# A change to a kernel

A Trainium2 kernel in Tile. Each change is traced through the code before it is run; then its result is given, and at the end why.

## The inputs

From the reference program:

~~~python
kernel_name = 'mk_adj_resnorm_d2_adj_512_022de6'
def setup_inputs(seed: int = 0):
    np.random.seed(seed)
    _w = jnp.asarray
    def _rec_inputs():
        import jax
        import jax.numpy as jnp
        _gk = jax.random.key(seed)
        x = -0.0002928 + 1 * jax.random.normal(jax.random.fold_in(_gk, 1), (32, 512, 512), jnp.float32)
        _w = (1.0 + jnp.arange(512, dtype=jnp.float32)) ** -0.5
        _w = _w / _w.mean()
        _pij = jnp.clip(0.03125 * _w[:, None] * _w[None, :], 0.0, 1.0)
        _a = jax.random.uniform(jax.random.fold_in(_gk, 2), (512, 512)) < _pij
        _a = jnp.logical_or(_a, jnp.eye(512, dtype=bool))
        _af = _a.astype(jnp.float32)
        adj = _af
        return x, adj
    x, adj = _rec_inputs()
    def _L0_gnn_setup():
        import jax, jax.numpy as jnp
        import numpy as np
        B, N, D = (4, 2048, 512)
        H, HD = (8, 64)
        key = jax.random.key(seed)
        ks = jax.random.split(key, 6)
        x = jax.random.normal(ks[0], (B, N, D), dtype=jnp.float32)
        adj = (jax.random.uniform(ks[1], (N, N)) < 0.1).astype(jnp.float32)
        adj = jnp.maximum(adj, jnp.eye(N, dtype=jnp.float32))
        s = 0.02
        Wq = jax.random.normal(ks[2], (D, H * HD), dtype=jnp.float32) * s
        Wk = jax.random.normal(ks[3], (D, H * HD), dtype=jnp.float32) * s
        Wv = jax.random.normal(ks[4], (D, H * HD), dtype=jnp.float32) * s
        bq = jnp.zeros((H * HD,), dtype=jnp.float32)
        bk = jnp.zeros((H * HD,), dtype=jnp.float32)
        bv = jnp.zeros((H * HD,), dtype=jnp.float32)
        return {'x': x, 'adj': adj, 'Wq': Wq, 'bq': bq, 'Wk': Wk, 'bk': bk, 'Wv': Wv, 'bv': bv}
    _L0_gnn_all = _L0_gnn_setup()
    _L0_gnn_in = {k: v for k, v in _L0_gnn_all.items() if k in ('Wq', 'bq', 'Wk', 'bk', 'Wv', 'bv', )}
    del _L0_gnn_all
    def _L1_gnn_setup():
        import jax, jax.numpy as jnp
        import numpy as np
        B, N, F_IN, F_OUT = (16, 2048, 512, 512)
        key = jax.random.key(seed)
        k1, k2, k3 = jax.random.split(key, 3)
        x = jax.random.normal(k1, (B, N, F_IN), dtype=jnp.float32)
        adj = jax.random.uniform(k2, (N, N), dtype=jnp.float32)
        bound = np.sqrt(6.0 / F_OUT)
        weight = jax.random.uniform(k3, (F_IN, F_OUT), dtype=jnp.float32, minval=-bound, maxval=bound)
        bias = jnp.zeros((F_OUT,), dtype=jnp.float32)
        return {'x': x, 'adj': adj, 'weight': weight, 'bias': bias}
    _L1_gnn_all = _L1_gnn_setup()
    _L1_gnn_in = {k: v for k, v in _L1_gnn_all.items() if k in ('weight', 'bias', )}
    del _L1_gnn_all
    return {
        "x": x,
        "adj": adj,
        "L0_gnn_Wq": _L0_gnn_in["Wq"],
        "L0_gnn_bq": _L0_gnn_in["bq"],
        "L0_gnn_Wk": _L0_gnn_in["Wk"],
        "L0_gnn_bk": _L0_gnn_in["bk"],
        "L0_gnn_Wv": _L0_gnn_in["Wv"],
        "L0_gnn_bv": _L0_gnn_in["bv"],
        "L1_gnn_weight": _L1_gnn_in["weight"],
        "L1_gnn_bias": _L1_gnn_in["bias"],
    }
~~~

## The kernel

This version passes the check below.

~~~python
from contextlib import ExitStack
import concourse.bass as bass
import concourse.tile as tile
from concourse import mybir
from concourse.bass import ts
from concourse.masks import make_identity
from concourse._compat import with_exitstack
F32 = mybir.dt.float32
I32 = mybir.dt.int32
U8 = mybir.dt.uint8
F32R = mybir.dt.float32r
AF = mybir.ActivationFunctionType
ALU = mybir.AluOpType
AX = mybir.AxisListType
P = 128
H = 8
HD = 64
EPS = 1e-5
MASKED = -1e9
FAR = 255.0
TINY = 1.1754943508222875e-38
CUT = 60.0
INV_LOW, INV_HIGH = 1e-25, 1e25
DEG_LOW, DEG_HIGH = 1e-12, 1e12
class InOrder:
    def __init__(self, tc, engine):
        self.tc, self.engine = tc, engine
    def __getattr__(self, name):
        op = getattr(self.engine, name)
        def pinned(*args, **kwargs):
            return self.tc.keep_in_program_order(op(*args, **kwargs))
        return pinned
@with_exitstack
def unshifted(
    ctx: ExitStack,
    tc: tile.TileContext,
    x: bass.AP,
    adj: bass.AP,
    Wq: bass.AP,
    bq: bass.AP,
    Wk: bass.AP,
    bk: bass.AP,
    Wv: bass.AP,
    bv: bass.AP,
    W1: bass.AP,
    b1: bass.AP,
    out: bass.AP,
):
    nc = tc.nc
    B, N, D = x.shape
    NT = N // P
    DT = D // P
    G = H // 2
    SCALE = 1.0 / HD**0.5
    tensor, vector, scalar, gpsimd = (InOrder(tc, e) for e in (nc.tensor, nc.vector, nc.scalar, nc.gpsimd))
    consts = ctx.enter_context(tc.tile_pool(name="consts", bufs=1))
    acts = ctx.enter_context(tc.tile_pool(name="acts", bufs=2))
    work = ctx.enter_context(tc.tile_pool(name="work", bufs=2))
    small = ctx.enter_context(tc.tile_pool(name="small", bufs=3))
    ps_mm = ctx.enter_context(tc.tile_pool(name="ps_mm", bufs=3, space=bass.MemoryType.PSUM))
    ps_sc = ctx.enter_context(tc.tile_pool(name="ps_sc", bufs=2, space=bass.MemoryType.PSUM))
    ps_av = ctx.enter_context(tc.tile_pool(name="ps_av", bufs=1, space=bass.MemoryType.PSUM))
    HALF = N // 2
    X = {}
    XT = consts.tile([P, 7, 2, HALF], F32, name="xT")
    def load_x(b, j):
        if b == 0 and j == 1:
            X[b, j] = work.tile([P, 8, DT, 32], F32, name="x1", tag="e", bufs=6)
        else:
            X[b, j] = acts.tile([P, 8, DT, 32], F32, name="x", bufs=1)
        for q in range(4):
            nc.sync.dma_start(
                X[b, j][32 * q : 32 * (q + 1)],
                x[b, ts(j, HALF), ts(q, P)].rearrange("(k s) (t r) -> s k t r", s=32, r=32),
            )
    def turn(b, j):
        vector.transpose(
            XT[:, 2 * j : 2 * j + 2].rearrange("p i u (k s) -> p (i u) k s", s=32),
            X.pop((b, j)).rearrange("p k t r -> p t k r"),
        )
        if j == 0 and b:
            load_x(b, 1)
    def combine(b, at):
        to, a, c = ((4, 2, 0), (5, 3, 4), (6, 3, 2), (2, 5, 1))[at]
        engine = gpsimd if b else vector
        engine.tensor_tensor(XT[:, to], XT[:, a], XT[:, c], ALU.subtract)
    R = {}
    def load_residual(b):
        if b < B - 2:
            t = acts.tile([P, NT, D], F32, name="xr", tag="zT", bufs=1)
            R[b] = [t[:, i, :] for i in range(NT)]
        elif b == B - 2:
            R[b] = [XT[:, i].rearrange("p u o -> p (u o)") for i in range(NT)]
        else:
            t = [acts.tile([P, 2, D], F32, name="xr2", tag="kq", bufs=5) for _ in range(2)]
            R[b] = [t[i // 2][:, i % 2, :] for i in range(NT)]
        for i in range(NT):
            nc.sync.dma_start(R[b][i], x[b, ts(i, P), :])
    def load_parts(w, name, engine):
        t = consts.tile([P, 7, 2, HALF], F32, name=name)
        for i in range(2):
            for q in range(4):
                engine.dma_start(
                    t[32 * q : 32 * (q + 1), 2 * i : 2 * i + 2].rearrange("r j u o -> r (j u) o"),
                    w[ts(q, P), ts(i, HALF)].rearrange("(t r) o -> r t o", r=32),
                )
        return t
    def weigh_part(t, engine, at):
        to, a, c, op = (
            (4, 2, 3, ALU.add), (5, 4, 0, ALU.subtract), (6, 0, 2, ALU.subtract), (2, 1, 5, ALU.subtract)
        )[at]
        engine.tensor_tensor(t[:, to], t[:, a], t[:, c], op)
    def weigh(t, engine):
        for at in range(4):
            weigh_part(t, engine, at)
    def load_row(v, name, engine):
        t = consts.tile([P, v.shape[0]], F32, name=name)
        engine.dma_start(t, bass.AP(tensor=v.tensor, offset=v.offset, ap=[[0, P], [1, v.shape[0]]]))
        return t
    def load_column(v, name):
        t = consts.tile([P, DT], F32, name=name)
        nc.sync.dma_start(t, v.rearrange("(t p) -> p t", p=P))
        return t
    load_x(0, 0)
    load_x(0, 1)
    wv = load_parts(Wv, "wv", nc.scalar)
    bv_r = load_row(bv, "bv_r", nc.scalar)
    bk_c = load_column(bk, "bk_c")
    bq_c = load_column(bq, "bq_c")
    wk = load_parts(Wk, "wk", nc.sync)
    wq = load_parts(Wq, "wq", nc.sync)
    adj_sb = acts.tile([P, NT, N], F32, name="yT")
    nc.sync.dma_start(adj_sb, adj.rearrange("(t p) o -> p t o", p=P))
    w1 = consts.tile([P, 7, 2, HALF], F32, name="w1")
    for i in range(2):
        nc.sync.dma_start(
            w1[:, 2 * i : 2 * i + 2].rearrange("p j u o -> p (j u) o"),
            W1[:, ts(i, HALF)].rearrange("(t p) o -> p t o", p=P),
        )
    b1_r = load_row(b1, "b1_r", nc.sync)
    ident = consts.tile([P, P], F32, name="ident")
    make_identity(nc, ident)
    minus_half = consts.tile([P, NT], F32, name="minus_half")
    gpsimd.memset(minus_half, -0.5)
    half = consts.tile([P, NT], F32, name="half")
    gpsimd.memset(half, 0.5)
    sel = consts.tile([P, 2, 32], F32, name="sel")
    gpsimd.memset(sel, 0.0)
    for c in range(2):
        gpsimd.memset(sel[:, c, c : c + 1], 1.0)
    FINE = consts.tile([P, B], F32, name="fine")
    maskT = consts.tile([P, NT, N], U8, name="maskT")
    adjT = consts.tile([P, NT, N], F32R, name="adjT")
    dis = consts.tile([P, NT], F32, name="dis")
    lost = consts.tile([P, NT], F32, name="lost")
    def adjacency(m):
        p = ps_mm.tile([P, N], F32, name="mm")
        for n in range(NT):
            tensor.transpose(p[:, ts(n, P)], adj_sb[:, n, ts(m, P)], ident)
        vector.tensor_scalar(maskT[:, m, :], p, 0.0, FAR, op0=ALU.is_equal, op1=ALU.mult)
        vector.tensor_copy(adjT[:, m, :], p)
        off = work.tile([P, N], F32, name="off", tag="e", bufs=6)
        vector.tensor_tensor(off, p, adjT[:, m, :], ALU.not_equal)
        vector.tensor_reduce(lost[:, m : m + 1], off, AX.X, ALU.add)
    deg = consts.tile([P, NT], F32, name="deg")
    rdeg = consts.tile([P, NT], F32, name="rdeg")
    eps2 = consts.tile([P, NT], F32, name="eps2")
    plain = consts.tile([P, NT], F32, name="plain")
    def degrees():
        vector.tensor_reduce(deg, adj_sb, AX.X, ALU.add)
        safe = consts.tile([P, NT], F32, name="safe")
        vector.tensor_scalar(safe, deg, DEG_LOW, None, op0=ALU.max)
        gpsimd.tensor_tensor(dis, safe, minus_half, ALU.pow)
        gpsimd.tensor_tensor(rdeg, safe, half, ALU.pow)
        vector.tensor_scalar(eps2, safe, EPS, None, op0=ALU.mult)
        vector.tensor_scalar(plain, deg, DEG_LOW, None, op0=ALU.is_gt)
        vector.scalar_tensor_tensor(plain, deg, DEG_HIGH, plain, op0=ALU.is_lt, op1=ALU.mult)
    KQ, V = {}, {}
    bias = consts.tile([P, 2, DT], F32, name="bias")
    step = consts.tile([P, 2, 2], F32, name="step")
    def biases():
        vector.tensor_copy(bias[:, 0], bk_c)
        vector.tensor_scalar(bias[:, 1], bq_c, SCALE, None, op0=ALU.mult)
        vector.tensor_sub(step, bias[:, :, 2:], bias[:, :, :2])
    def value_biases():
        vector.tensor_sub(bv_r[:, HALF:], bv_r[:, HALF:], bv_r[:, :HALF])
    def seven(multiply, first, middle, out):
        t = {}
        def piece(k, i, j):
            p = ps_mm.tile([P, 2, HALF], F32, name="mm")
            multiply(p, i, j)
            if k == 0:
                t["e1"] = work.tile([P, 2, HALF], F32, name="e1", bufs=1)
                first(t["e1"], p)
            elif k == 1:
                vector.tensor_add(out(0, 0), t["e1"], p)
            elif k == 2:
                t["u1"] = t["e1"]
                vector.tensor_add(t["u1"], t["e1"], p)
            elif k == 3:
                t["u2"] = work.tile([P, 2, HALF], F32, name="u2", bufs=1)
                middle(t["u2"], t["u1"], p)
            elif k == 4:
                vector.tensor_add(out(1, 1), t["u2"], p)
                vector.tensor_add(t["u1"], t["u1"], p)
            elif k == 5:
                vector.tensor_sub(out(1, 0), t["u2"], p)
            elif k == 6:
                vector.tensor_add(out(0, 1), t["u1"], p)
        order = [(0, 0), (1, 1), (5, 5), (6, 6), (4, 4), (3, 2), (2, 3)]
        return [(2.1, piece, (k, *args)) for k, args in enumerate(order)]
    def values_of(b):
        def multiply(p, i, j):
            for r in range(2):
                for u in range(2):
                    tensor.matmul(
                        p[:, r, :], XT[:, j, u, ts(r, P)], wv[:, i, u, :],
                        start=u == 0, stop=u == 1,
                    )
        def first(e1, p):
            V[b] = acts.tile([P, NT, D], F32, name="v")
            vector.tensor_add(e1, p, bv_r[:, None, :HALF].to_broadcast([P, 2, HALF]))
        def middle(u2, u1, p):
            vector.tensor_add(u2, u1, p)
            vector.tensor_add(u2, u2, bv_r[:, None, HALF:].to_broadcast([P, 2, HALF]))
        def out(i, j):
            return V[b][:, 2 * j : 2 * j + 2, ts(i, HALF)]
        return seven(multiply, first, middle, out)
    def keys_and_queries(b, r):
        def multiply(p, i, j):
            for c, w in enumerate((wk, wq)):
                for u in range(2):
                    tensor.matmul(
                        p[:, c, :], w[:, i, u, ts(r, P)], XT[:, j, u, :],
                        start=u == 0, stop=u == 1,
                    )
        def first(e1, p):
            for g in (r, r + 2):
                KQ[b, g] = acts.tile([P, 2, N], F32, name="kq", bufs=5)
            for c in range(2):
                scalar.activation(e1[:, c], p[:, c], AF.Identity, bias=bias[:, c, r : r + 1], scale=1.0)
        def middle(u2, u1, p):
            for c in range(2):
                vector.scalar_tensor_tensor(
                    u2[:, c], u1[:, c], step[:, c, r : r + 1], p[:, c], op0=ALU.add, op1=ALU.add
                )
        def out(i, j):
            return KQ[b, r + 2 * i][:, :, ts(j, HALF)]
        return seven(multiply, first, middle, out)
    def turns(b):
        return [(0, turn, (b, 0))], [(0, turn, (b, 1))] + [(0, combine, (b, k)) for k in range(4)]
    E, ACC, AV, SM, YT, HI, LO = {}, {}, {}, {}, {}, {}, {}
    def scores(s):
        b, g, jj = s
        E[s] = [work.tile([P, 2, N], F32, name="e", bufs=6) for _ in range(2)]
        for l in range(2):
            j = 2 * jj + l
            e = E[s][l]
            p = ps_sc.tile([P, 2, N], F32, name="sc")
            for k in range(2):
                r = slice(k * HD, (k + 1) * HD)
                tensor.matmul(p[:, k, :], KQ[b, g][r, 0, ts(j, P)], KQ[b, g][r, 1, :], start=True, stop=True)
            vector.scalar_tensor_tensor(
                e, p, CUT, maskT[:, j, None, :].to_broadcast([P, 2, N]), op0=ALU.min, op1=ALU.subtract
            )
            scalar.activation(e, e, AF.Exp)
    def accumulate(s):
        b, g, jj = s
        n = 2 * ORDER.index(g) + jj
        a = None
        if b == B - 1:
            if n in (2, 6, 7):
                a = XT[:, 0:2] if n == 7 else XT[:, 4:6]
                a = a.rearrange("p k u o -> p k (u o)")
            elif n == 3:
                a = acts.tile([P, 2, N], F32, name="acc3", tag="kq", bufs=5)
        if a is None and (jj == 0 or b == B - 1):
            a = work.tile([P, 2, N], F32, name="acc", bufs=2)
        if a is not None:
            ACC.setdefault((b, g), []).append(a)
            gpsimd.tensor_add(a, E[s][0], E[s][1])
        else:
            for l in range(2):
                gpsimd.tensor_add(ACC[b, g][0], ACC[b, g][0], E[s][l])
    def values(s):
        b, g, jj = s
        e = E.pop(s)
        if jj == 0:
            AV[b, g] = ps_av.tile([P, N], F32, name="av")
        av = AV[b, g]
        for l in range(2):
            j = 2 * jj + l
            for k in range(2):
                tensor.matmul(
                    av[k * HD : (k + 1) * HD, :], V[b][:, j, ts(2 * g + k, HD)], e[l][:, k, :],
                    start=j == 0, stop=j == NT - 1,
                )
        if jj == 0:
            return
        yb = work.tile([P, 4, NT, 32], F32, name="yb", bufs=1)
        vector.transpose(
            yb.rearrange("p l i s -> p i l s"), av.rearrange("p (i r l) -> p i l r", i=NT, l=4)
        )
        if g == ORDER[0]:
            YT[b] = acts.tile([P, NT, D], F32, name="yT")
        for q in range(4):
            nc.sync.dma_start(
                YT[b][:, :, (4 * g + q) * 32 : (4 * g + q + 1) * 32],
                yb[32 * q : 32 * (q + 1)],
            )
    def sums(b, c):
        p = ps_mm.tile([P, N], F32, name="mm")
        for q in range(4):
            parts = ACC[b, ORDER[2 * c + q // 2]]
            for k, a in enumerate(parts):
                tensor.matmul(
                    p[32 * q : 32 * (q + 1), :], sel[:, c, :], a[:, q % 2, :],
                    start=k == 0, stop=k == len(parts) - 1,
                )
        if c == 0:
            SM[b] = work.tile([P, N], F32, name="sT", bufs=1)
            if b < B - 1:
                scalar.copy(SM[b], p)
            else:
                vector.tensor_scalar(SM[b], p, 1e-36, None, op0=ALU.max)
        else:
            vector.scalar_tensor_tensor(SM[b], p, 1e-36, SM[b], op0=ALU.max, op1=ALU.add)
    def statistics(y, mv):
        st = small.tile([P, 6], F32, name="st")
        vector.bn_stats(st, y)
        vector.bn_aggr(mv, st)
    def roots(mv, eps):
        k = mv.shape[1]
        ve = small.tile([P, k], F32, name="ve")
        if eps is None:
            vector.tensor_scalar(ve, mv[:, :, 1], EPS, None, op0=ALU.add)
        else:
            vector.tensor_tensor(ve, mv[:, :, 1], eps, ALU.add)
        low = small.tile([P, k], F32, name="nmu")
        vector.tensor_scalar(low, mv[:, :, 0], -1.0, None, op0=ALU.mult)
        rstd = small.tile([P, k], F32, name="rstd")
        gpsimd.tensor_tensor(rstd, ve, minus_half[:, :k], ALU.pow)
        add = small.tile([P, k], F32, name="add")
        gpsimd.tensor_tensor(add, low, rstd, ALU.mult)
        return rstd, add
    def finish(b):
        t = {}
        def inverse(cs):
            sT = SM[b]
            p = ps_mm.tile([P, NT, 2, 2, 32], F32, name="mm")
            for i in range(NT):
                tensor.transpose(p[:, i].rearrange("p a k r -> p (a k r)"), sT[:, ts(i, P)], ident)
            if cs[0] == 0:
                t["inv"] = small.tile([P, NT, H], F32, name="inv")
            inv = t["inv"].rearrange("p i (a c k) -> p i a c k", a=2, c=2)
            for c in cs:
                vector.reciprocal(inv[:, :, :, c], p[:, :, :, :, c])
        def judge():
            inv = t["inv"].rearrange("p i h -> p (i h)")
            low = small.tile([P, NT * H], F32, name="low")
            vector.tensor_scalar(low, inv, INV_LOW, None, op0=ALU.is_gt)
            vector.scalar_tensor_tensor(low, inv, INV_HIGH, low, op0=ALU.is_lt, op1=ALU.mult)
            vector.tensor_reduce(FINE[:, b : b + 1], low, AX.X, ALU.add)
        def add(i):
            y = YT[b][:, i, :]
            vector.tensor_mul(
                y.rearrange("p (h d) -> p h d", h=H), y.rearrange("p (h d) -> p h d", h=H),
                t["inv"][:, i, :, None].to_broadcast([P, H, HD]),
            )
            gpsimd.tensor_add(y, y, R[b][i])
        def add_half(i, c):
            y = YT[b][:, i, :].rearrange("p (a c k d) -> p a c k d", a=2, c=2, k=2)
            r = R[b][i].rearrange("p (a c q) -> p a c q", a=2, c=2)
            inv = t["inv"][:, i, :].rearrange("p (a c k) -> p a c k", a=2, c=2)
            for a in range(2):
                vector.tensor_mul(
                    y[:, a, c], y[:, a, c], inv[:, a, c, :, None].to_broadcast([P, 2, HD])
                )
            to = y[:, :, c].rearrange("p a k d -> p a (k d)")
            gpsimd.tensor_add(to, to, r[:, :, c])
        def measure(i):
            if i == 0:
                t["mv"] = small.tile([P, NT, 2], F32, name="mv")
            statistics(YT[b][:, i, :], t["mv"][:, i, :])
        def root():
            t["rstd"], t["add"] = roots(t["mv"], None)
        def norm(i):
            if i == 0:
                if b < B - 1:
                    HI[b], LO[b] = (acts.tile([P, NT, D], F32R, name=k, bufs=1) for k in ("hi", "lo"))
                    LO[b] = [LO[b][:, k, :] for k in range(NT)]
                else:
                    HI[b] = acts.tile([P, NT, D], F32R, name="hi2", tag="v")
                    lo = [acts.tile([P, 2, D], F32R, name="lo2", tag="kq", bufs=5) for _ in range(2)]
                    LO[b] = [lo[k // 2][:, k % 2, :] for k in range(NT)]
            x1 = YT[b][:, i, :]
            scalar.activation(
                x1, x1, AF.Identity, bias=t["add"][:, i : i + 1], scale=t["rstd"][:, i : i + 1]
            )
            scalar.activation(HI[b][:, i, :], x1, AF.Copy, scale=dis[:, i : i + 1])
        def split(i):
            x1 = YT[b][:, i, :]
            vector.scalar_tensor_tensor(
                LO[b][i], x1, dis[:, i : i + 1], HI[b][:, i, :], op0=ALU.mult, op1=ALU.subtract
            )
            gpsimd.tensor_add(x1, x1, b1_r)
        def grow(i):
            x1 = YT[b][:, i, :]
            scalar.activation(x1, x1, AF.Copy, scale=rdeg[:, i : i + 1])
        def block(f):
            return [(0, f, (i,)) for i in range(NT)]
        return dict(
            early=[(0.6, inverse, ((0,),))] + [(0, add_half, (i, 0)) for i in range(NT)],
            late=[(0.6, inverse, ((1,),))] + [(0, add_half, (i, 1)) for i in range(NT)],
            inverse=[(0.6, inverse, ((0, 1),))], add=block(add), measure=block(measure), root=[(0, root, ())],
            judge=[(0, judge, ())], norm=block(norm), split=block(split), grow=block(grow),
        )
    def weave(side, main):
        out, done = [], 0
        for k, piece in enumerate(main):
            due = len(side) * (k + 1) // len(main)
            out += side[done:due] + [piece]
            done = due
        return out + side[done:]
    def convolve(b):
        t = {}
        last = b == B - 1
        def first(d):
            p = ps_mm.tile([P, N], F32, name="mm")
            for m in range(NT):
                tensor.matmul(p, HI[b][:, m, ts(d, P)], adjT[:, m, :], start=m == 0, stop=False)
                tensor.matmul(p, LO[b][m][:, ts(d, P)], adjT[:, m, :], start=False, stop=m == NT - 1)
            take(d, p, scalar.copy)
        def block(m):
            if m == 0:
                t["p"] = [ps_sc.tile([P, 2, N], F32, name="sc") for _ in range(2)]
            for d in range(DT):
                p = t["p"][d // 2][:, d % 2]
                tensor.matmul(p, HI[b][:, m, ts(d, P)], adjT[:, m, :], start=m == 0, stop=False)
                tensor.matmul(p, LO[b][m][:, ts(d, P)], adjT[:, m, :], start=False, stop=m == NT - 1)
        def unload(d):
            take(d, t["p"][d // 2][:, d % 2], vector.tensor_copy if d % 2 else scalar.copy)
        def take(d, p, copy):
            if d == 0:
                t["z"] = acts.tile([P, 4, 2, HALF], F32, name="zT", bufs=1)
            i, u = divmod(d, 2)
            z = t["z"].rearrange("p (j i) u n -> p j i u n", i=2)
            copy(z[:, :, i, u], p.rearrange("p (j n) -> p j n", j=2))
        def slot(k):
            return t["z"][:, k] if k < 4 else t["parts"][:, k - 4]
        def combine(at):
            if at == 0:
                t["parts"] = acts.tile([P, 3, 2, HALF], F32, name="parts", tag="hi", bufs=1)
            to, a, c = ((4, 2, 0), (5, 3, 4), (6, 3, 2), (2, 5, 1))[at]
            engine = vector if last and at < 2 else gpsimd
            engine.tensor_tensor(slot(to), slot(a), slot(c), ALU.subtract)
        def of(tile, i, j):
            return tile[:, 2 * j : 2 * j + 2, ts(i, HALF)]
        def second(k, i, j):
            p = ps_mm.tile([P, 2, HALF], F32, name="mm")
            for r in range(2):
                for u in range(2):
                    tensor.matmul(
                        p[:, r, :], slot(j)[:, u, ts(r, P)], w1[:, i, u, :], start=u == 0, stop=u == 1
                    )
            if k == 0:
                tags = dict(tag="lo", bufs=1) if b < B - 3 or b == B - 2 else dict(tag="v")
                t["y"] = acts.tile([P, NT, D], F32, name="y", **tags)
                t["e1"] = work.tile([P, 2, HALF], F32, name="e1", bufs=1)
                scalar.copy(t["e1"], p)
            y = t["y"]
            if k == 0:
                vector.tensor_add(of(y, 0, 0), of(YT[b], 0, 0), p)
            elif k == 1:
                vector.tensor_add(of(y, 0, 0), of(y, 0, 0), p)
            elif k == 2:
                vector.tensor_add(t["e1"], t["e1"], p)
                gpsimd.tensor_add(of(y, 0, 1), of(YT[b], 0, 1), t["e1"])
            elif k == 3:
                t["u2"] = work.tile([P, 2, HALF], F32, name="u2", bufs=1)
                vector.tensor_add(t["u2"], t["e1"], p)
                gpsimd.tensor_add(of(y, 1, 0), of(YT[b], 1, 0), t["u2"])
                gpsimd.tensor_add(of(y, 1, 1), of(YT[b], 1, 1), t["u2"])
            elif k == 4:
                vector.tensor_add(of(y, 0, 1), of(y, 0, 1), p)
            elif k == 5:
                vector.tensor_sub(of(y, 1, 0), of(y, 1, 0), p)
            elif k == 6:
                vector.tensor_add(of(y, 0, 1), of(y, 0, 1), p)
                vector.tensor_add(of(y, 1, 1), of(y, 1, 1), p)
        def measure(n):
            if n == 0:
                t["mv"] = small.tile([P, NT, 2], F32, name="mv2")
            statistics(t["y"][:, n, :], t["mv"][:, n, :])
        def root(n, k):
            t[n] = roots(t["mv"][:, n : n + k], eps2[:, n : n + k])
        def store(n, at):
            y = t["y"][:, n, :]
            rstd, add = (a[:, n - at : n - at + 1] for a in t[at])
            if last and n == NT - 1:
                vector.tensor_scalar(y, y, rstd, add, op0=ALU.mult, op1=ALU.add)
            else:
                scalar.activation(y, y, AF.Identity, bias=add, scale=rstd)
            nc.sync.dma_start(out[b, ts(n, P), :], y)
        order = [(0, 0), (1, 1), (5, 5), (6, 6), (2, 3), (3, 2), (4, 4)]
        return dict(
            first=[(2.1, first, (d,)) for d in range(DT)],
            block=[(2.1, block, (m,)) for m in range(NT)],
            unload=[(0, unload, (d,)) for d in range(DT)],
            parts=[(0, combine, (k,)) for k in range(4)],
            second=[(2.1, second, (k, *args)) for k, args in enumerate(order)],
            measure=[(0, measure, (n,)) for n in range(NT)],
            root=[(0, root, (0, NT))],
            store=[(0, store, (n, 0)) for n in range(NT)],
            roots=[(0, root, (n, 2)) for n in (0, 2)],
            stores=[(0, store, (n, n - n % 2)) for n in range(NT)],
        )
    def run(pieces, share=1.0):
        due = share * sum(c for c, _, _ in pieces)
        done = 0
        while pieces and (done < due or share == 1.0):
            c, f, args = pieces.pop(0)
            f(*args)
            done += c
    ORDER = (0, 2, 1, 3)
    blocks = [(b, g) for b in range(B) for g in ORDER]
    S = len(blocks)
    weigh(wv, gpsimd)
    run(sum(turns(0), []))
    weigh(wk, gpsimd)
    scalar.activation(wq[:, :4], wq[:, :4], AF.Copy, scale=SCALE)
    first = values_of(0)
    run(first[:2])
    value_biases()
    biases()
    if B > 1:
        load_x(1, 0)
    run(first[2:])
    masks = [(0, adjacency, (m,)) for m in range(NT)]
    first = keys_and_queries(0, 0)
    run(first[:1])
    weigh(wq, vector)
    run(first[1:])
    run(weave(masks, keys_and_queries(0, 1)))
    one, two = turns(1)
    run(one)
    side, rest, held = [], [], None
    for k in range(S + 1):
        b, at = divmod(k, G)
        if at == 1:
            run(side)
            if b:
                load_residual(b - 1)
            if b + 2 < B:
                load_x(b + 2, 0)
            if b + 1 < B:
                main, kq = values_of(b + 1) + keys_and_queries(b + 1, 0), keys_and_queries(b + 1, 1)
                turn0, turn1 = turns(b + 2) if b + 2 < B else ([], [])
                main += kq[:5]
            if b == 0:
                w1_parts = [(0, weigh_part, (w1, gpsimd, i)) for i in range(4)]
                side = main[:7] + [(0, degrees, ())] + weave(w1_parts, main[7:]) + turn0 + kq[5:] + turn1
            elif b < B - 1:
                f, c = finish(b - 1), convolve(b - 1)
                norm, split, grow = f["norm"], f["split"], f["grow"]
                add, measure = f["add"], f["measure"]
                beside = {
                    0: rest[:1], 1: rest[1:2], 2: rest[2:3], 4: rest[3:4], 5: rest[4:5] + f["inverse"],
                    6: rest[5:6] + add[:2], 7: rest[6:] + add[2:], 9: measure[:2], 10: measure[2:3],
                    11: measure[3:] + f["root"], 12: f["judge"], 13: norm[:2], 14: norm[2:3] + split[:1],
                    15: norm[3:] + split[1:2], 16: split[2:3], 17: split[3:], 18: turn0,
                }
                side = sum(([piece] + beside.get(i, []) for i, piece in enumerate(main)), [])
                side += c["first"] + c["parts"] + grow + kq[5:] + turn1[:1]
                if b < B - 2:
                    s = c["second"]
                    side += s[:1] + turn1[1:2] + s[1:4] + turn1[2:3] + s[4:5] + turn1[3:4]
                    side += s[5:6] + c["measure"][:1] + turn1[4:] + s[6:] + c["measure"][1:2]
                    rest = c["measure"][2:] + c["root"] + c["store"]
                else:
                    held = c
            else:
                f, c = finish(b - 1), convolve(b - 1)
                s, norm, split = held["second"], f["norm"], f["split"]
                side = s[:1] + f["inverse"] + s[1:2] + f["add"][:2] + s[2:3] + f["add"][2:] + s[3:4] + f["measure"][:2]
                side += s[4:5] + f["measure"][2:] + f["root"] + s[5:6] + f["judge"] + held["measure"][:2] + s[6:]
                spread = norm[:2] + held["measure"][2:3] + split[:1] + norm[2:3] + held["measure"][3:] + split[1:2]
                spread += held["root"] + norm[3:] + split[2:] + held["store"]
                side += [(0.5, *piece[1:]) for piece in spread] + c["first"] + c["parts"] + f["grow"]
        if k < S:
            scores((*blocks[k], 0))
        if k:
            values((*blocks[k - 1], 0))
            values((*blocks[k - 1], 1))
            if k % 2 == 0:
                sums(blocks[k - 1][0], (k - 1) % G // 2)
        if k < S:
            accumulate((*blocks[k], 0))
            scores((*blocks[k], 1))
            accumulate((*blocks[k], 1))
        if k == 0:
            run(two)
        if k == S - 2:
            load_residual(B - 1)
            last = finish(B - 1)
        if k == S - 1:
            run(last["early"])
        run(side, 1.0 / (G - (at - 1) % G))
    f, e = last, convolve(B - 1)
    s, norm, split, block, add = c["second"], f["norm"], f["split"], e["block"], f["late"][1:]
    run(s[:2] + f["late"][:1] + add[:2] + s[2:3] + add[2:] + s[3:4] + f["measure"] + f["root"] + s[4:5])
    run(norm[:2] + s[5:6] + split[:1] + block[:1] + norm[2:3] + split[1:2] + s[6:] + block[1:2])
    run(norm[3:] + split[2:3] + block[2:3] + split[3:] + block[3:] + f["judge"])
    count = small.tile([P, 1], F32, name="count")
    more = small.tile([P, 1], F32, name="more")
    ones = small.tile([P, 1], F32, name="ones")
    bad = small.tile([1, 1], I32, name="bad")
    vector.tensor_reduce(count, FINE, AX.X, ALU.add)
    vector.tensor_reduce(more, lost, AX.X, ALU.add)
    vector.tensor_sub(count, count, more)
    vector.tensor_reduce(more, plain, AX.X, ALU.add)
    vector.tensor_add(count, count, more)
    vector.memset(ones, 1.0)
    run(e["unload"] + e["parts"] + f["grow"])
    s, tail = e["second"], c["measure"] + c["root"] + c["store"]
    run(s[:1] + tail[:1] + s[1:2] + tail[1:2] + s[2:3] + tail[2:3] + s[3:4] + tail[3:5] + s[4:5])
    p = ps_mm.tile([1, 1], F32, name="mm")
    tensor.matmul(p, count, ones, start=True, stop=True)
    vector.tensor_scalar(bad, p, -1.0, float(P * B * NT * H + N), op0=ALU.mult, op1=ALU.add)
    run(s[5:6] + e["measure"][:2] + e["roots"][:1] + tail[5:7] + s[6:] + e["measure"][2:] + e["roots"][1:])
    run(e["stores"][:2] + tail[7:] + e["stores"][2:])
    return nc.values_load(bad, min_val=0, max_val=P * B * NT * H + N * N + N)
@with_exitstack
def general(
    ctx: ExitStack,
    tc: tile.TileContext,
    x: bass.AP,
    adj: bass.AP,
    Wq: bass.AP,
    bq: bass.AP,
    Wk: bass.AP,
    bk: bass.AP,
    Wv: bass.AP,
    bv: bass.AP,
    W1: bass.AP,
    b1: bass.AP,
    out: bass.AP,
):
    nc = tc.nc
    B, N, D = x.shape
    NT = N // P
    DT = D // P
    SCALE = 1.0 / HD**0.5
    consts = ctx.enter_context(tc.tile_pool(name="consts", bufs=1))
    acts = ctx.enter_context(tc.tile_pool(name="acts", bufs=2))
    work = ctx.enter_context(tc.tile_pool(name="work", bufs=3))
    small = ctx.enter_context(tc.tile_pool(name="small", bufs=4))
    ps_mm = ctx.enter_context(tc.tile_pool(name="ps_mm", bufs=2, space=bass.MemoryType.PSUM))
    ps_sc = ctx.enter_context(tc.tile_pool(name="ps_sc", bufs=2, space=bass.MemoryType.PSUM))
    ps_tr = ctx.enter_context(tc.tile_pool(name="ps_tr", bufs=2, space=bass.MemoryType.PSUM))
    ps_av = ctx.enter_context(tc.tile_pool(name="ps_av", bufs=2, space=bass.MemoryType.PSUM))
    X = {}
    def load_x(b):
        X[b] = acts.tile([P, NT, D], F32, name="x")
        nc.sync.dma_start(X[b], x[b].rearrange("(t p) d -> p t d", p=P))
    def load_weight(w, name, pool=consts):
        t = pool.tile([P, DT, w.shape[1]], F32, name=name)
        nc.sync.dma_start(t, w.rearrange("(t p) o -> p t o", p=P))
        return t
    def load_row(v, name):
        t = consts.tile([P, v.shape[0]], F32, name=name)
        nc.sync.dma_start(t, bass.AP(tensor=v.tensor, offset=v.offset, ap=[[0, P], [1, v.shape[0]]]))
        return t
    def load_column(v, name):
        t = consts.tile([P, DT], F32, name=name)
        nc.sync.dma_start(t, v.rearrange("(t p) -> p t", p=P))
        return t
    load_x(0)
    wq = load_weight(Wq, "wq")
    wk = load_weight(Wk, "wk")
    bk_c = load_column(bk, "bk_c")
    bq_c = load_column(bq, "bq_c")
    wv = load_weight(Wv, "wv")
    bv_r = load_row(bv, "bv_r")
    adj_sb = load_weight(adj, "ob", acts)
    w1 = load_weight(W1, "w1")
    b1_r = load_row(b1, "b1_r")
    ident = consts.tile([P, P], F32, name="ident")
    make_identity(nc, ident)
    minus_half = consts.tile([P, NT], F32, name="minus_half")
    nc.gpsimd.memset(minus_half, -0.5)
    bq_s = consts.tile([P, DT], F32, name="bq_s")
    nc.vector.tensor_scalar(bq_s, bq_c, SCALE, None, op0=ALU.mult)
    mask = consts.tile([P, NT, N], F32, name="mask")
    nc.vector.tensor_scalar(mask, adj_sb, 0.0, MASKED, op0=ALU.is_equal, op1=ALU.mult)
    naT = consts.tile([P, NT, N], F32, name="naT")
    def norm_adj():
        deg = consts.tile([P, NT], F32, name="deg")
        nc.vector.tensor_reduce(deg, adj_sb, AX.X, ALU.add)
        pos = consts.tile([P, NT], F32, name="pos")
        nc.vector.tensor_scalar(pos, deg, 0.0, None, op0=ALU.is_gt)
        safe = consts.tile([P, NT], F32, name="safe")
        nc.vector.tensor_scalar(safe, deg, TINY, None, op0=ALU.max)
        root = consts.tile([P, NT], F32, name="root")
        nc.gpsimd.tensor_tensor(root, safe, minus_half, ALU.pow)
        dis = consts.tile([P, NT], F32, name="dis")
        nc.vector.tensor_mul(dis, root, pos)
        for n in range(NT):
            nc.vector.tensor_scalar(adj_sb[:, n, :], adj_sb[:, n, :], dis[:, n : n + 1], None, op0=ALU.mult)
        for m in range(NT):
            p = ps_mm.tile([P, N], F32, name="mm")
            for n in range(NT):
                nc.tensor.transpose(p[:, ts(n, P)], adj_sb[:, n, ts(m, P)], ident)
            nc.vector.tensor_scalar(naT[:, m, :], p, dis[:, m : m + 1], None, op0=ALU.mult)
    QT, KT, V = {}, {}, {}
    def project(b):
        xb = X[b]
        xT = acts.tile([P, DT, N], F32, name="xT", bufs=1)
        for d in range(DT):
            p = ps_mm.tile([P, N], F32, name="mm")
            for n in range(NT):
                nc.tensor.transpose(p[:, ts(n, P)], xb[:, n, ts(d, P)], ident)
            nc.scalar.copy(xT[:, d, :], p)
        QT[b] = acts.tile([P, DT, N], F32, name="qT")
        KT[b] = acts.tile([P, DT, N], F32, name="kT")
        V[b] = acts.tile([P, NT, D], F32, name="v")
        for w, bias, scale, to in ((wk, bk_c, 1.0, KT[b]), (wq, bq_s, SCALE, QT[b])):
            for o in range(DT):
                p = ps_mm.tile([P, N], F32, name="mm")
                for d in range(DT):
                    nc.tensor.matmul(p, w[:, d, ts(o, P)], xT[:, d, :], start=d == 0, stop=d == DT - 1)
                nc.scalar.activation(to[:, o, :], p, AF.Identity, bias=bias[:, o : o + 1], scale=scale)
        for n in range(NT):
            p = ps_mm.tile([P, D], F32, name="mm")
            for d in range(DT):
                nc.tensor.matmul(p, xT[:, d, ts(n, P)], wv[:, d, :], start=d == 0, stop=d == DT - 1)
            nc.vector.tensor_add(V[b][:, n, :], p, bv_r)
    E, ET, SUMS, AV, X1 = {}, {}, {}, {}, {}
    def scores(s):
        b, i, h = s
        r = slice((h % 2) * HD, (h % 2 + 1) * HD)
        p = ps_sc.tile([P, N], F32, name="sc")
        nc.tensor.matmul(p, QT[b][r, h // 2, ts(i, P)], KT[b][r, h // 2, :], start=True, stop=True)
        neg = work.tile([P, N], F32, name="neg")
        low = small.tile([P, 1], F32, name="low")
        nc.vector.tensor_tensor_reduce(
            neg, p, mask[:, i, :], scale=-1.0, scalar=3.4028234663852886e38, op0=ALU.add, op1=ALU.min, accum_out=low
        )
        if h == 0:
            SUMS[b, i] = small.tile([P, H], F32, name="sums")
        E[s] = work.tile([P, N], F32, name="e", bufs=4)
        nc.scalar.activation(
            E[s], neg, AF.Exp, bias=low, scale=-1.0, accum_out=SUMS[b, i][:, h : h + 1]
        )
    def turn(s):
        e = E.pop(s)
        p = ps_tr.tile([P, NT, P], F32, name="tr")
        for j in range(NT):
            nc.tensor.transpose(p[:, j, :], e[:, ts(j, P)], ident)
        ET[s] = work.tile([P, NT, P], F32, name="eT")
        if s[2] % 2:
            nc.vector.tensor_copy(ET[s], p)
        else:
            nc.scalar.copy(ET[s], p)
    def layer_norm(to, y):
        st = small.tile([P, 6], F32, name="st")
        nc.vector.bn_stats(st, y)
        mv = small.tile([P, 2], F32, name="mv")
        nc.vector.bn_aggr(mv, st)
        ve = small.tile([P, 1], F32, name="ve")
        nc.vector.tensor_scalar(ve, mv[:, 1:2], EPS, None, op0=ALU.add)
        rstd = small.tile([P, 1], F32, name="rstd")
        nc.gpsimd.tensor_tensor(rstd, ve, minus_half[:, 0:1], ALU.pow)
        nc.vector.tensor_scalar(to, y, mv[:, 0:1], rstd, op0=ALU.subtract, op1=ALU.mult)
    def values(s):
        b, i, h = s
        if h == 0:
            AV[b, i] = ps_av.tile([P, H, HD], F32, name="av")
        av = AV[b, i]
        et = ET.pop(s)
        for j in range(NT):
            nc.tensor.matmul(
                av[:, h, :], et[:, j, :], V[b][:, j, ts(h, HD)], start=j == 0, stop=j == NT - 1
            )
        if h < H - 1:
            return
        inv = small.tile([P, H], F32, name="inv")
        nc.vector.reciprocal(inv, SUMS.pop((b, i)))
        y = work.tile([P, D], F32, name="y")
        nc.vector.tensor_mul(
            y.rearrange("p (h d) -> p h d", h=H), av, inv[:, :, None].to_broadcast([P, H, HD])
        )
        nc.gpsimd.tensor_add(y, y, X[b][:, i, :])
        if i == 0:
            X1[b] = acts.tile([P, NT, D], F32, name="x1")
        layer_norm(X1[b][:, i, :], y)
    def convolve(b):
        x1 = X1.pop(b)
        zT = acts.tile([P, DT, N], F32, name="zT", bufs=1)
        for d in range(DT):
            p = ps_mm.tile([P, N], F32, name="mm")
            for m in range(NT):
                nc.tensor.matmul(p, x1[:, m, ts(d, P)], naT[:, m, :], start=m == 0, stop=m == NT - 1)
            nc.scalar.copy(zT[:, d, :], p)
        ob = acts.tile([P, NT, D], F32, name="ob")
        for n in range(NT):
            xb1 = work.tile([P, D], F32, name="xb1", bufs=2)
            nc.gpsimd.tensor_add(xb1, x1[:, n, :], b1_r)
            p = ps_mm.tile([P, D], F32, name="mm")
            for d in range(DT):
                nc.tensor.matmul(p, zT[:, d, ts(n, P)], w1[:, d, :], start=d == 0, stop=d == DT - 1)
            y = work.tile([P, D], F32, name="y")
            nc.vector.tensor_add(y, p, xb1)
            layer_norm(ob[:, n, :], y)
        nc.sync.dma_start(out[b].rearrange("(t p) d -> p t d", p=P), ob)
    steps = [(b, i, h) for b in range(B) for i in range(NT) for h in range(H)]
    S = len(steps)
    PER = NT * H
    project(0)
    norm_adj()
    for k in range(S + 3):
        if k < S:
            b, at = divmod(k, PER)
            if at == PER // 2 and b + 1 < B:
                project(b + 1)
            scores(steps[k])
        if 2 <= k < S + 2:
            turn(steps[k - 2])
        if k >= 3:
            values(steps[k - 3])
            b, at = divmod(k - 3, PER)
            if at == 0 and b + 1 < B:
                load_x(b + 1)
            if at == 8 and b:
                convolve(b - 1)
    convolve(B - 1)
def kernel_body(tc: tile.TileContext, *args: bass.AP):
    bad = unshifted(tc, *args)
    with tc.If(bad > 0):
        general(tc, *args)
_INS = [
    "x",
    "adj",
    "L0_gnn_Wq",
    "L0_gnn_bq",
    "L0_gnn_Wk",
    "L0_gnn_bk",
    "L0_gnn_Wv",
    "L0_gnn_bv",
    "L1_gnn_weight",
    "L1_gnn_bias",
]
_OUTS = [((32, 512, 512), "float32")]
def kernel(**inputs):
    import numpy as _np
    import concourse.bacc as _bacc
    import concourse.tile as _tile
    from concourse import mybir as _mybir
    from concourse.bass_utils import run_bass_kernel_spmd as _run
    nc = _bacc.Bacc("TRN2", target_bir_lowering=False, num_devices=1)
    arrays, args = {}, []
    for name in _INS:
        a = _np.ascontiguousarray(inputs[name])
        arrays[f"in_{name}_dram"] = a
        args.append(nc.dram_tensor(f"in_{name}_dram", a.shape, _mybir.dt.from_np(a.dtype), kind="ExternalInput").ap())
    for i, (shape, dtype) in enumerate(_OUTS):
        dt = _mybir.dt.from_np(_np.dtype(dtype))
        args.append(nc.dram_tensor(f"out_{i}_dram", shape, dt, kind="ExternalOutput").ap())
    with _tile.TileContext(nc) as tc:
        kernel_body(tc, *args)
    r = _run(nc, [arrays], core_ids=[0])
    got = tuple(r.results[0][f"out_{i}_dram"] for i in range(len(_OUTS)))
    return got[0]
~~~

## The check

Each version is built for the chip and then run in the instruction-level simulator with its race detector on. The run must end, and the outputs must be finite and agree with the reference within bounds. A version can fail by a data race, a semaphore race, a deadlock, NaN or inf, wrong values, a read of memory that it has not written, or a refusal by the build. The simulator fills memory that was never written with NaN and refuses most reads of bytes that still belong to an earlier tile. Tile gives a tile its slot at its first write; tiles of one tag take their slots in the order in which the code first writes them, while other ready work may be reordered; a deadlock over slots is found when the kernel is built.

## Change 1, to the kernel above

~~~diff
--- before.py
+++ after.py
@@ -442,7 +442,7 @@
             take(d, t["p"][d // 2][:, d % 2], vector.tensor_copy if d % 2 else scalar.copy)
         def take(d, p, copy):
             if d == 0:
-                t["z"] = acts.tile([P, 4, 2, HALF], F32, name="zT", bufs=1)
+                t["z"] = XT[:, :4] if last else acts.tile([P, 4, 2, HALF], F32, name="zT", bufs=1)
             i, u = divmod(d, 2)
             z = t["z"].rearrange("p (j i) u n -> p j i u n", i=2)
             copy(z[:, :, i, u], p.rearrange("p (j n) -> p j n", j=2))
@@ -450,7 +450,7 @@
             return t["z"][:, k] if k < 4 else t["parts"][:, k - 4]
         def combine(at):
             if at == 0:
-                t["parts"] = acts.tile([P, 3, 2, HALF], F32, name="parts", tag="hi", bufs=1)
+                t["parts"] = XT[:, 4:] if last else acts.tile([P, 3, 2, HALF], F32, name="parts", tag="hi", bufs=1)
             to, a, c = ((4, 2, 0), (5, 3, 4), (6, 3, 2), (2, 5, 1))[at]
             engine = vector if last and at < 2 else gpsimd
             engine.tensor_tensor(slot(to), slot(a), slot(c), ALU.subtract)
@@ -581,12 +581,15 @@
                     held = c
             else:
                 f, c = finish(b - 1), convolve(b - 1)
-                s, norm, split = held["second"], f["norm"], f["split"]
-                side = s[:1] + f["inverse"] + s[1:2] + f["add"][:2] + s[2:3] + f["add"][2:] + s[3:4] + f["measure"][:2]
-                side += s[4:5] + f["measure"][2:] + f["root"] + s[5:6] + f["judge"] + held["measure"][:2] + s[6:]
-                spread = norm[:2] + held["measure"][2:3] + split[:1] + norm[2:3] + held["measure"][3:] + split[1:2]
-                spread += held["root"] + norm[3:] + split[2:] + held["store"]
-                side += [(0.5, *piece[1:]) for piece in spread] + c["first"] + c["parts"] + f["grow"]
+                s, norm, split, add = held["second"], f["norm"], f["split"], f["add"]
+                ending = {
+                    S - 3: s[:1] + f["inverse"] + s[1:2] + add[:2] + s[2:3] + add[2:],
+                    S - 2: s[3:4] + f["measure"][:2] + s[6:] + f["measure"][2:] + f["root"] + f["judge"],
+                    S - 1: s[4:5] + norm[:3] + split[:1] + s[5:6] + norm[3:] + split[1:],
+                    S: [],
+                }
+        if k == S - 1:
+            load_residual(B - 1)
         if k < S:
             scores((*blocks[k], 0))
         if k:
@@ -600,17 +603,20 @@
             accumulate((*blocks[k], 1))
         if k == 0:
             run(two)
-        if k == S - 2:
-            load_residual(B - 1)
+        if k >= S - 3:
+            run(ending[k])
+        else:
+            run(side, 1.0 / (G - (at - 1) % G))
+        if k == S - 1:
             last = finish(B - 1)
-        if k == S - 1:
             run(last["early"])
-        run(side, 1.0 / (G - (at - 1) % G))
-    f, e = last, convolve(B - 1)
-    s, norm, split, block, add = c["second"], f["norm"], f["split"], e["block"], f["late"][1:]
-    run(s[:2] + f["late"][:1] + add[:2] + s[2:3] + add[2:] + s[3:4] + f["measure"] + f["root"] + s[4:5])
-    run(norm[:2] + s[5:6] + split[:1] + block[:1] + norm[2:3] + split[1:2] + s[6:] + block[1:2])
-    run(norm[3:] + split[2:3] + block[2:3] + split[3:] + block[3:] + f["judge"])
+    end, e = last, convolve(B - 1)
+    s, first, norm, split, block, add = c["second"], c["first"], end["norm"], end["split"], e["block"], end["late"][1:]
+    run(first[:1] + end["late"][:1] + add[:2] + first[1:2] + add[2:] + first[2:3] + end["measure"][:2] + first[3:])
+    run(end["measure"][2:] + end["root"] + c["parts"] + f["grow"] + held["measure"] + s[:1] + norm[:1] + s[1:2])
+    run(norm[1:2] + split[:1] + s[2:3] + block[:1] + norm[2:3] + split[1:2] + s[3:4] + block[1:2] + norm[3:])
+    run(split[2:3] + s[4:5] + block[2:3] + split[3:] + block[3:] + e["unload"] + e["parts"] + s[5:] + end["grow"])
+    run(held["root"] + end["judge"])
     count = small.tile([P, 1], F32, name="count")
     more = small.tile([P, 1], F32, name="more")
     ones = small.tile([P, 1], F32, name="ones")
@@ -621,14 +627,13 @@
     vector.tensor_reduce(more, plain, AX.X, ALU.add)
     vector.tensor_add(count, count, more)
     vector.memset(ones, 1.0)
-    run(e["unload"] + e["parts"] + f["grow"])
     s, tail = e["second"], c["measure"] + c["root"] + c["store"]
-    run(s[:1] + tail[:1] + s[1:2] + tail[1:2] + s[2:3] + tail[2:3] + s[3:4] + tail[3:5] + s[4:5])
+    run(held["store"] + s[:1] + tail[:1] + s[1:2] + tail[1:2] + s[2:3] + tail[2:3] + s[3:4] + tail[3:5] + s[4:5])
     p = ps_mm.tile([1, 1], F32, name="mm")
     tensor.matmul(p, count, ones, start=True, stop=True)
     vector.tensor_scalar(bad, p, -1.0, float(P * B * NT * H + N), op0=ALU.mult, op1=ALU.add)
     run(s[5:6] + e["measure"][:2] + e["roots"][:1] + tail[5:7] + s[6:] + e["measure"][2:] + e["roots"][1:])
-    run(e["stores"][:2] + tail[7:] + e["stores"][2:])
+    run(tail[7:] + e["stores"])
     return nc.values_load(bad, min_val=0, max_val=P * B * NT * H + N * N + N)
 @with_exitstack
 def general(
~~~

### Trace

1. The hunks, with B=32, G=4, S=128, `held`=convolve(29), `f`=finish(30), `c`=convolve(30), `e`=convolve(31).
 - `take`: the last batch's `z` becomes `XT[:, :4]` in place of a tile of tag `zT`.
 - `combine`: the last batch's `parts` becomes `XT[:, 4:]` in place of a tile of tag `hi`.
 - `ending` replaces `side` for k=125..128. `held["second"]` is issued as 0,1,2 | 3,6 | 4,5. It touches tags `yT`, `v`, `hi`, `lo`, `e1`, `u2`, `mm`.
 - `load_residual(31)` (tag `kq`) moves from the end of k=126 to the start of k=127.
 - The tail takes `c["first"]`, `c["parts"]`, `f["grow"]` and the measure, root and store of `held`.
 - The final stores are reordered.

2. The `XT` views. `XT` is `[P, 7, 2, HALF]`, so the views are `[P,4,2,256]` and `[P,3,2,256]`, the shapes of the tiles they replace. Both are fp32 SBUF, legal for the copies, the subtractions and the matmul operand. Earlier uses:
 - `R[30]` in `XT[:, 0..3]` is read by `add` at k=125.
 - The accumulators for n=2, 6 (`XT[:, 4:6]`) and n=7 (`XT[:, 0:2]`) are last read by `sums(31, 1)` at k=128.

 `e["unload"]` is issued later and writes slots 0–3 through d=0..3. `e["parts"]` writes 4, 5, 6, 2. All of this precedes `e["second"]`, so every read sees this batch's data.

3. Does issuing piece 6 before 4 and 5 change a value? Piece 6 adds into `of(y, 0, 1)`, first written in piece 2, and into `of(y, 1, 1)`, first written in piece 3. Both are issued before it. Piece 4 adds into `of(y, 0, 1)` and piece 5 subtracts from `of(y, 1, 0)`. Only the summation order moves.

4. Tags `hi` and `zT`, one slot each. `parts` of batch 29 holds `hi`, and it is read through `slot(5)`, `slot(6)` and `slot(4)` in pieces 2, 3 and 6, done by k=126. `norm(0)` writes `HI[30]` at k=127, so the slot is free. `z` of batch 29 is last read by piece 5 at k=127, and `c["first"]` writes the next `zT` in the tail.

5. Tag `yT`. `YT[b] = acts.tile([P, NT, D], F32, name="yT")` uses the pool's `bufs=2`. On a middle trip, b=20, `side` holds all of `convolve(19)["second"]` and is drained by k=84 (share 1.0). `YT[21]` is first written at k=85, into the slot that `YT[19]` has left.

 The last trip differs, since batch 29's second product is held back. At k=125 `values(31, 0, 1)` issues
 `nc.sync.dma_start(YT[b][:, :, ...], yb[32 * q : 32 * (q + 1)])`,
 the first write of `YT[31]`. `YT[29]` and `YT[30]` occupy both slots. `YT[30]` is read until `c["second"]` in the tail, so these DMAs wait for the release of `YT[29]`.

6. When is `YT[29]` last read? Pieces 0 and 2 read it, and last piece 3:
 `vector.tensor_add(t["u2"], t["e1"], p)`
 `gpsimd.tensor_add(of(y, 1, 0), of(YT[b], 1, 0), t["u2"])`
 `gpsimd.tensor_add(of(y, 1, 1), of(YT[b], 1, 1), t["u2"])`.

 The removed block ran `side` with share 1/4 at k=125. Its total cost was 14.7 + 0.6 + 15×0.5 + 8.4 = 31.2, so 7.8 was due. The running cost went 2.1, 2.7, 4.8, 6.9 and then 9.0 at piece 3, so piece 3 was issued inside k=125. In the new code `ending[125]` stops after `s[2:3] + add[2:]`. `s[3:4]` opens `ending[126]`, which runs at the bottom of k=126.

7. What stands on the vector engine before that `u2` add? At k=126, above `run(ending[k])`, `values(31, 2, 1)` issues
 `yb = work.tile([P, 4, NT, 32], F32, name="yb", bufs=1)`
 `vector.transpose(yb.rearrange(...), av.rearrange(...))`.
 The tag has one slot, still held by the `yb` of k=125, whose readers are the four DMAs of step 5.

 Could the scheduler move the `u2` add ahead of this transpose? Both go through `vector`, an `InOrder` whose every call returns `self.tc.keep_in_program_order(op(...))`. The order is pinned, and the Trainium skill ("PSUM — Partial Sum Buffer") states that the VectorE queue is strict FIFO. The chain is:
 - the transpose at k=126 needs the `yb` slot;
 - that slot needs the DMAs of k=125 to finish;
 - the DMAs need a `yT` slot;
 - that slot needs the GpSimd adds of piece 3;
 - those read `u2`;
 - the add that writes `u2` is pinned behind the transpose at k=126.

 The other exit, `YT[30]`, has readers still later in the vector order (`norm`'s statistics in `f["measure"]`, `split`, `c["second"]`). The cycle closes with no way out.

8. Tag `kq`, five slots. `KQ[31, 0..3]` take four, and `acc3` is written at k=125. `KQ[31,0]` and `KQ[31,2]` are last read at k=124 and 125, and `acc3` by `sums` at k=126. At k=127 only `KQ[31,3]` and possibly `KQ[31,1]` remain, so the two `xr2` tiles fit. `last["early"]` reads `R[31]` after those loads. In the tail the two `lo2` tiles join at most the two `xr2`.

9. Tags `v` (2 slots) and `lo` (1 slot).
 - `y` of batch 29 follows `V[30]`, last read at k=124.
 - `hi2` follows `V[31]`, last read at k=128.
 - `y` of batch 31 needs `y` of 29 stored, and `held["store"]` stands directly before `s[:1]` of `e`.
 - `y` of batch 30 takes `lo` after `c["first"]` has read all of `LO[30]`.

10. Small tags, three slots each. `mv2` has three tiles: held, c, e. `rstd` and `add` are written in the order end, held, c, e, e. The fourth follows end's, released after `norm[3:]`, and the fifth follows held's, released after its store. `sT` of batch 30 is read by `inverse` at k=125, before `sums(31, 0)` at k=126.

11. Data order in the tail. `held["measure"]` follows piece 5. `f["grow"]` follows `split` and precedes `c["second"]`. `end["grow"]` follows `split[3:]` and precedes `e["second"]`. `end["judge"]` writes `FINE[:, 31]` before the `count` reduce. `tail[7:]` uses the roots from `tail[4]`.

12. Weighing. Steps 2–4 and 8–11 close, and no value, space or unwritten-read fault was found. Steps 5–7 give a cycle over the `yb` and `yT` slots through the pinned vector order, caused by moving piece 3 of `held["second"]` from k=125 to the bottom of k=126. It does not depend on timing, and a deadlock over slots is found when the kernel is built, before any instruction runs. The expected first failure is a deadlock.

Verdict before the run: it deadlocks (chance of passing: 6 in 100).

### Result

The version deadlocked.

~~~text
DeadlockException: Deadlock detected!
Tile yT_16894 (needed by I-16895, InstDMACopy from kernel.py::307) is waiting for a slot of tag 'yT' (without tag= or offset=, a tile's tag is its name) of pool 'acts' (bufs=2); all of that tag's slots are held by yT_15893, yT_16428.
Tile yb_16973 (needed by I-16974, InstStreamTranspose from kernel.py::31) is waiting for a slot of tag 'yb' (without tag= or offset=, a tile's tag is its name) of pool 'work' (bufs=1); all of that tag's slots are held by yb_16892.
Tile sc_17055 (needed by I-17056, InstMatmult from kernel.py::31) is waiting for a slot of tag 'sc' (without tag= or offset=, a tile's tag is its name) of pool 'ps_sc' (bufs=2); all of that tag's slots are held by sc_16994, sc_16999.
If the tiles on a line above must be live at the same time, raise bufs= for their tag or give some of them another tag.
  line 874, in kernel: with _tile.TileContext(nc) as tc:
~~~

## Trying a fix

Steps 5 to 7 found this fault: yT_16894 is YT[31], its holders yT_15893 and yT_16428 are YT[29] and YT[30], and yb_16973 waits on yb_16892. The sc_17055 line is likely downstream. Piece 3 must be issued before k=126's transpose.

~~~diff
--- before.py
+++ after.py
@@ -584,6 +584,6 @@
                 s, norm, split, add = held["second"], f["norm"], f["split"], f["add"]
                 ending = {
-                    S - 3: s[:1] + f["inverse"] + s[1:2] + add[:2] + s[2:3] + add[2:],
-                    S - 2: s[3:4] + f["measure"][:2] + s[6:] + f["measure"][2:] + f["root"] + f["judge"],
+                    S - 3: s[:1] + f["inverse"] + s[1:2] + add[:2] + s[2:3] + add[2:] + s[3:4],
+                    S - 2: f["measure"][:2] + s[6:] + f["measure"][2:] + f["root"] + f["judge"],
                     S - 1: s[4:5] + norm[:3] + split[:1] + s[5:6] + norm[3:] + split[1:],
                     S: [],
~~~

Piece 3, the last reader of YT[29], is now pinned ahead of the k=126 transpose, so YT[31] gets its slot, its DMAs end and `yb` frees. The piece order stays 0 to 3, 6, 4, 5, and `u2` gains no live tile. A second cycle hidden in the rearranged tail remains possible, but the counts for `v`, `kq`, `lo`, `hi`, `zT` and the three-slot small tags close, so a pass is likely. Chance of passing: 88 in 100.

The patched version passed the check.

The pass confirms the cause: with `s[3:4]` in `ending[S - 3]` the build finds no cycle, and the tail's tag counts hold. It was not run on a chip. The patch cures the fault for the check by restoring the order of one piece. It gives up only piece 3's place at k=126. Issuing that piece at k=126 ahead of `values` would likely also open the cycle, but no run tested it.

## Why change 1 failed

The rule comes from the message and the code: the first write of a tile needs a free slot of its tag, and instructions under `keep_in_program_order` keep their order. A slot's last reader must therefore not wait, through pinned order, for work that needs that slot. Before the change the quarter share protected these lines, as it issued piece 3 ahead of the next `yb` transpose.

On a chip. The build stops while the instructions are being ordered, so no program exists and nothing reaches a chip.

The trace in hindsight. Step 7 decided it: its chain from the `yb` transpose through the `yT` slot back to the `u2` add is the one that the patched version breaks by moving one piece. Step 6's sums (31.2, 7.8, 9.0) recount correctly.

Step 1's tag list is loose: batch 29's second product does not touch tag `lo`, since its `y` takes tag `v`; in `ending` only `norm` and `split` of batch 30 use `lo`. That product also reads `z`, which is of tag `zT`.

Step 2 has a false claim: the accumulators "for n=2, 6" are said to be last read by `sums(31, 1)` at k=128. The n=2 accumulator belongs to g=2 and is last read by `sums(31, 0)` at k=126; of those that step 2 names, n=6 and n=7 are read at k=128.

Step 9 overstates one need. `y` of batch 31 does not have to wait for the store of `y` of batch 29, since `hi2`, the other holder of tag `v`, is last read by `block[3:]`, which is issued before `e["second"]`.

The trace named no second fault, and the pass of the patched version showed none. Its conclusions on values and on tags `kq`, `v`, `lo` and the small tags could not be tested while the build stopped; the passing run agrees with them.

To carry over. When a change delays a piece of a hand-woven schedule, find which tile that piece reads last and who next needs a slot of that tag. Then check whether an instruction pinned ahead of the piece, or ahead of work whose result the piece needs, waits for that slot, directly or through other tiles such as a staging tile whose slots are all held.
